# A change to a kernel

A Trainium2 kernel in raw Bass. Each change is traced through the code before it is run; then its result is given, and at the end why.

## The inputs

From the reference program:

~~~python
kernel_name = 'mk_flamingo_gated_d1_seqx_r4_635fb9'
~~~

The reference program's inputs, by name, type and shape:

~~~text
x: float32 [32, 128, 512]
ctx_512: float32 [32, 128, 128]
g_xattn: float32 [1]
g_ffn: float32 [1]
L0_xattn_Wq: float32 [2048, 512]
L0_xattn_w_kc_q: float32 [16, 128, 384]
L0_xattn_w_kc_kv: float32 [16, 128, 128]
L0_xattn_W_qr: float32 [16, 384, 64]
L0_xattn_W_kr: float32 [16, 128, 64]
L0_xattn_Wo: float32 [512, 2048]
L0_ffn_router: float32 [512, 8]
L0_ffn_w_up_gate: float32 [8, 512, 704]
L0_ffn_w_down: float32 [8, 352, 512]
L0_ffn_shared_w_up_gate: float32 [512, 2816]
L0_ffn_shared_w_down: float32 [1408, 512]
~~~

## The kernel

This version passes the check below. Parts that the changes do not touch are left out, as marked.

~~~python
from contextlib import ExitStack
import concourse.bass as bass
from concourse import mybir
F32 = mybir.dt.float32
BF16 = mybir.dt.bfloat16
I32 = mybir.dt.int32
F16 = mybir.dt.float16
ALU = mybir.AluOpType
ACT = mybir.ActivationFunctionType
AX = mybir.AxisListType
P = 128
NB = 32
S = 128
D = 512
KT = D // P
H = 16
R = 64
DQ = 384
NPAIR = H // 2
UPB = 4
NU = NB * UPB
NG = NB // 2
EPS = 1e-5
RSQRT_SEED = float(0x5F3759DF)
RSQRT_OPS = 11
E = 8
I = 352
CAP = 1280
J = 1408
JT = J // P
SLICE = KT * 2 * P + D
PIECE = SLICE // 2
IT = 3
IW = [P, P, I - 2 * P]
XW = KT * 2 * I + IT * D
XPIECE = XW // 4
TPX = CAP // P
NS = E * TPX
IP = IT * P
TOKEN_MID = NB * S // 2
HI, LO = 0, 1
PASSES = ((HI, HI), (HI, LO), (LO, HI))
FIRST_STEP, LOOP_STEP, LOOPS, LAST_STEP = -24, 16, 5, 135
FFN_FIRST = 98
XS_STEP = 118
BODY = 16
def build(nc, x, kv_t, kv_n, gates, Wq, w_qk, W_qr, W_kr, w_kv, Wo_t, router, tables, w_shared, w_expert,
          route_const, token_ids, out):
    ctx = ExitStack()
    with ctx:
        def sem(name):
            return ctx.enter_context(nc.semaphore(name))
        def bank(name):
            return ctx.enter_context(nc.psum_tensor(name, [P, 512], F32))
        ARENA = 53200
        arena = ctx.enter_context(nc.sbuf_tensor("arena", [P, ARENA], F32))
        taken = [0]
        def words(n):
            at = taken[0]
            taken[0] += (n + 7) // 8 * 8
            assert taken[0] <= ARENA, taken[0]
            return arena[:, at:at + n]
        def halves(region):
            return region.bitcast(BF16)
        table_sb = words(4 * P)
        router_sb = words(KT * E).rearrange("p (t e) -> p t e", t=KT)
# ... lines 67 to 115 left out
        x_ln = words(2 * D).rearrange("p (b n) -> p b n", b=2)
        xn1_rows = [halves(words(D)).rearrange("p (l n) -> p l n", l=2) for _ in range(2)]
# ... lines 118 to 123 left out
        def xT2(b):
            region = xT2_region if b < NB - 1 else k_region[:, 5120:5888]
            return halves(region).rearrange("p (l t n) -> p l t n", l=3, t=KT)
# ... lines 127 to 153 left out
        def reuse(n, r=1):
            at = used[r]
            used[r] += n
            assert used[r] <= spare[r].shape[1], (used, spare[r].shape)
            return spare[r][:, at:at + n]
# ... lines 159 to 187 left out
        o_bank = [bank("o0"), bank("o1")]
        p_bank = bank("p_bank")
        m_bank = bank("m_bank")
        ab_bank = [score_bank[0], score_bank[1], o_bank[0], o_bank[1]]
        def piece_bank(q):
            return score_bank[1] if q % 2 == 1 and q < 6 else p_bank
# ... lines 194 to 198 left out
        x1_d = nc.dram_tensor("x1_d", [NB, S, D], F32, kind="Internal").ap()
        xn2_d = nc.dram_tensor("xn2_d", [NB * S, 2 * D], BF16, kind="Internal").ap()
        y_d = nc.dram_tensor("y_d", [8, S, D], F32, kind="Internal").ap()
        xrow_d = nc.dram_tensor("xrow_d", [E * CAP, D], F32, kind="Internal").ap()
# ... lines 203 to 225 left out
        xn1_hi, xn1_lo = sem("xn1_hi"), sem("xn1_lo")
        xT1_in = [sem("xT1_in0"), sem("xT1_in1")]
        lg_mm, lg_up, xn2_hi = sem("lg_mm"), sem("lg_up"), sem("xn2_hi")
# ... lines 229 to 234 left out
        y_in, y_out = sem("y_in"), sem("y_out")
        gu_mm, silu_done, h_mul, h_hi, h_lo = sem("gu_mm"), sem("silu_done"), sem("h_mul"), sem("h_hi"), sem("h_lo")
        acc_mm, y_done, comb_1, comb_2 = sem("acc_mm"), sem("y_done"), sem("comb_1"), sem("comb_2")
        route_step, masked, ranked, rank_up = sem("route_step"), sem("masked"), sem("ranked"), sem("rank_up")
# ... lines 239 to 253 left out
        def wait(eng, s, c, per, it):
            if it is None:
                if c > 0:
                    eng.wait_ge(s, c)
            else:
                assert c > 0
                eng.wait_ge(s, it * per + c)
        def at(c, per, it):
            return c if it is None else it * per + c
        def run_steps(eng, step, last=LAST_STEP):
            for k in range(-12, LOOP_STEP):
                step(k, None)
            with eng.Fori(0, LOOPS) as it:
                for k in range(LOOP_STEP, LOOP_STEP + BODY):
                    step(k, it)
            for k in range(LOOP_STEP + BODY * LOOPS, last + 1):
                step(k, None)
        def within(i, n):
            return 0 <= i < n
        def head_of(hg, h):
            return 8 * (hg // 2) + 2 * h + hg % 2
        def run_shared(eng, step):
            for v in range(22, 33):
                step(v, None)
            with eng.Fori(0, 2) as it:
                for v in range(33, 55):
                    step(v, it)
            for v in range(77, 89):
                step(v, None)
        def run_experts(eng, step, first=0, last=NS + 3):
            for k in range(first, 6):
                step(k, None)
            with eng.Fori(0, 3) as it:
                for k in range(6, 6 + 2 * TPX):
                    step(k, it)
            for k in range(6 + 6 * TPX, last):
                step(k, None)
        def attention_over(eng):
            for s, c in ((o_mm, NB), (x1_done, NB), (lg_mm, NB), (lg_up, NB), (xn2_ready, NB), (xn2_lo, NB),
                         (ropeN_step, 6 * NG)):
                eng.wait_ge(s, c)
            for p in range(2):
                for s in (x1_out, xn2_out):
                    eng.wait_ge(s[p], 16 * NB // 2)
        @block.sync
        def _(sp):
            def step(k, it):
                m = k % 8
                u = k + 3
                if within(u, NU):
                    wait(sp, share_lo, u + 1, 16, it)
                    if it is not None:
                        sp.sem_inc(turn_begun, 1)
                    sp.dma_start_transpose(pT[u % 4].rearrange("p l (h n) -> p (l h) n", h=4),
                                           share[u % 2].rearrange("p l n -> p (l n)")).then_inc(pT_in[u % 4], 16)
                if m == 1:
                    g = (k + 23) // 8
                    if within(g, NG):
                        wait(sp, ropeT_step, 5 * g, 10, it)
                        sp.dma_start(kvT_raw, kv_t[at(g, 2, it)]).then_inc(kvt_in, 16)
# ... lines 314 to 322 left out
                if m == 3:
                    g = k // 8 + 2
                    if within(g, NG):
                        for s in range(2):
                            wait(sp, xn1_lo, 2 * g + s + 1, 4, it)
                            if it is not None:
                                sp.sem_inc(turn_begun, 1)
                            sp.dma_start_transpose(
                                xT1[g % 2].rearrange("p l t n -> p (l t) n")[:, :, s * S:(s + 1) * S],
                                xn1_rows[s].rearrange("p l n -> p (l n)")).then_inc(xT1_in[g % 2], 16)
                if m == 4:
                    g = k // 8 + 3
                    if within(g, NG) and g > 0:
                        wait(sp, xn1_lo, 2 * g, 4, it)
                        sp.dma_start(x_ln, x_g[at(g, 2, it)]).then_inc(xln_in, 16)
                if m == 5:
                    g = k // 8 - 1
# ... lines 340 to 360 left out
            def turn_xn2(b, it):
                if within(b, NB):
                    wait(sp, lg_mm, b if b < NB - 1 else 0, 4, it)
                    if it is not None:
                        sp.sem_inc(turn_begun, 1)
                    sp.dma_start_transpose(xT2(b).rearrange("p l t n -> p (l t) n"),
                                           xn2_rows[b % 2].rearrange("p l n -> p (l n)")).then_inc(xT2_in[b % 2], 16)
# ... lines 368 to 370 left out
            def load_xs(g, it, parts=range(4)):
                for i in parts:
                    sp.dma_start_transpose(xs[g % 2].rearrange("p l t n -> p (l t) n")[:, :, i * S:(i + 1) * S],
                                           xn2_g[at(g, 2, it), i * S:(i + 1) * S]).then_inc(xs_in[g % 2], 16)
            wo_h = Wo_t.rearrange("(h k) n -> h k n", h=H)
            def load_m(h):
                wait(sp, mf_lo, h - 3, 0, None)
                sp.dma_start(mf_ring[:, h % 4, 0:D], wo_h[h]).then_inc(wo_in[h % 4], 16)
                sp.dma_start(mf_ring[:, h % 4, D:], w_kv[h]).then_inc(wo_in[h % 4], 16)
            def load_wsh(n):
                sp.wait_ge(m_mm, H)
                wait(sp, wsh_lo, n - 2, 0, None)
                sp.dma_start(wsh_raw[:, n % 3, :], w_shared[n // 2, :, (n % 2) * PIECE:(n % 2 + 1) * PIECE])\
                    .then_inc(wsh_in[n % 3], 16)
            def load_wx(n, it):
                wait(sp, wx_lo, n - 1, 8, it)
                sp.dma_start(wx_raw[:, n % 2, :], w_x[at(n // 4, 2, it), n % 4]).then_inc(wx_in[n % 2], 16)
# ... lines 388 to 390 left out
            def load_a(c):
                heads = slice(4 * c, 4 * c + 4)
                sp.dma_start(wqk_sb[:, :, heads, :].rearrange("p t h k -> p t (h k)"), w_qk4[c]).then_inc(wa_in[c], 16)
                sp.dma_start(wqr_sb[:, :, heads, :].rearrange("p t h r -> p t (h r)"), W_qr4[c]).then_inc(wa_in[c], 16)
            load_a(0)
            sp.dma_start(x_ln, x_g[0]).then_inc(xln_in, 16)
            load_a(1)
            step(-23, None)
# ... lines 399 to 416 left out
            run_steps(sp, step, XS_STEP - 1)
            sp.wait_ge(scored, NU // 2 - 4)
            sp.wait_ge(pr_mm, 8 * NG)
            for p in range(2):
                sp.wait_ge(xn2_out[p], 16 * 2)
            for k in range(XS_STEP, LAST_STEP + 1):
                step(k, None)
                if k < XS_STEP + 4:
                    load_xs(0, None, [k - XS_STEP])
            sp.wait_ge(ct_mm, NU)
            turn_xn2(NB - 1, None)
            load_wsh(12)
# ... lines 429 to 485 left out
            def shared_step(v, it):
                g, m = v // JT, v % JT
                if v in (28, 32):
                    sp.wait_ge(y_out, 16 * (12 if v == 28 else 16))
                    sp.dma_start(y_sb, y_t[1] if v == 28 else x1_t[2]).then_inc(y_in, 16)
                if 24 <= v < 32:
                    t = v - 24
# ... lines 493 to 504 left out
            def store_out(t, c, it):
                wait(sp, comb_2, c + 1, 8, it)
                sp.dma_start(out[at(t, 8, it)], y_sb[:, t % 4, :]).then_inc(y_out, 16)
# ... lines 508 to 513 left out
        def _(pe):
            def step(k, it):
# ... lines 516 to 544 left out
                if within(u, NU) and u % 2 == 0:
                    g, b, hg = u // 8, u // 4, u % 4
                    wait(pe, exped, u, 16, it)
                    wait(pe, pr_lo, 6 if u == 0 else 8 * g + 2 * hg + 4, 16, it)
                    cols = slice((b % 2) * S, (b % 2 + 1) * S)
                    for i in range(4):
# ... lines 551 to 558 left out
                if within(q, 8 * NG):
                    g, j = q // 8, q % 8
                    wait(pe, pr_lo, q if q >= 6 else q - 1, 16, it)
                    if q in (0, 1):
                        pe.wait_ge(b_lo, 4 + 4 * q)
# ... lines 564 to 587 left out
            def misc(k, it):
                c = k // 8
                if k % 8 in (7, 1):
                    b = 2 * (c - 1) if k % 8 == 7 else 2 * c - 3
                    if within(b, NB - 2):
                        wait(pe, lg_up, b, 4, it)
                        route(b, m_bank, it)
            def route(b, bank, it):
                wait(pe, xT2_in[b % 2], 16 * (b // 2 + 1), 32, it)
                if b == 0:
                    pe.wait_ge(router_split, 5)
                for n in range(3 * KT):
                    mm = pe.matmul(bank[:, 0:3 * E], lhsT=xT2(b)[:, n // KT, n % KT, :],
                                   rhs=router_w[:, n % KT].rearrange("p w e -> p (w e)"),
                                   start=(n == 0), stop=(n == 3 * KT - 1))
                mm.then_inc(lg_mm, 1)
            def fuse_m(h):
                pe.wait_ge(mf_lo, h + 1)
                if h < 2:
                    pe.wait_ge(b_lo, 5 + h)
                else:
                    pe.wait_ge(m_lo, h - 1)
                for n, (a, w) in enumerate(PASSES):
                    mm = pe.matmul(o_bank[h % 2][:, :], lhsT=mf_w[:, h % 4, a, D:], rhs=mf_w[:, h % 4, w, 0:D],
                                   start=(n == 0), stop=(n == 2))
                mm.then_inc(m_mm, 1)
# ... lines 614 to 639 left out
            pe.wait_ge(const_in, 64)
            def gate_up(v, it, parts=(0, 1)):
                g, m = v // JT, v % JT
                wait(pe, h_mul, v - 1, 22, it)
                if m == 0:
                    wait(pe, xs_in[g % 2], 64 * (g // 2 + 1), 64, it)
                if g == 0:
                    pe.wait_ge(wsh_lo, 2 * (m + 1))
                for c in parts:
                    dst = (gate_bank, up_bank)[c][v % 2]
                    for n in range(3 * KT):
                        t, (a, w) = n // 3, PASSES[n % 3]
                        col = t * 2 * P + c * P
                        mm = pe.matmul(dst[:, :], lhsT=wsh[m][:, a, col:col + P], rhs=xs[g % 2][:, w, t, :],
                                       start=(n == 0), stop=(n == 3 * KT - 1))
                if 1 in parts:
                    mm.then_inc(gu_mm, 1)
            def down(v, it):
                g, m = v // JT, v % JT
                wait(pe, h_lo, v + 1, 22, it)
                for t in range(4):
                    if m == 0 and v > 0:
                        wait(pe, y_done, 4 * g - 3 + t, 8, it)
                    for n, (a, w) in enumerate(PASSES):
                        mm = pe.matmul(acc_bank[t][:, :], lhsT=hsh[v % 2][:, a, t * P:(t + 1) * P],
                                       rhs=wsh[m][:, w, KT * 2 * P:], start=(m == 0 and n == 0),
                                       stop=(m == JT - 1 and n == 2))
                    if v == 8 * JT - 1:
                        mm.then_inc(acc_mm, 1)
                if m == JT - 1 and v < 8 * JT - 1:
                    mm.then_inc(acc_mm, 1)
            for k in range(-12, NU - 1):
                step(k, None)
            gate_up(0, None)
            step(NU - 1, None)
            for k in range(NU, LAST_STEP + 1):
                step(k, None)
            pe.wait_ge(lg_up, NB - 2)
            gate_up(1, None)
            gate_up(2, None, (0,))
            pe.wait_ge(x1_done, NB)
            for b in (NB - 2, NB - 1):
                route(b, o_bank[b % 2], None)
            pe.wait_ge(lg_up, NB)
            down(0, None)
            for v in range(22):
                if v == 4:
                    pe.wait_ge(masked, 1)
                    pe.wait_ge(h_mul, 3)
                    pe.matmul(gate_bank[0][:, 0:N8], lhsT=route_sb[:, 0:P], rhs=mask32, start=True, stop=True)
                    pe.matmul(gate_bank[0][:, N8:2 * N8], lhsT=route_sb[:, P:2 * P], rhs=mask32,
                              start=True, stop=True).then_inc(ranked, 1)
                    down(3, None)
                    pe.wait_ge(rank_up, 1)
                if v == 14:
                    pe.wait_ge(h_mul, 13)
                    pe.wait_ge(onehots, 8)
                    for n in range(2 * NB):
                        mm = pe.matmul(gate_bank[0][:, 0:NS], lhsT=low_is[:, n // NB, n % NB, :],
                                       rhs=high_is[:, n // NB, n % NB, :], start=(n == 0), stop=(n == 2 * NB - 1))
                    mm.then_inc(slots_mm, 1)
                    down(13, None)
                    pe.wait_ge(slots_up, 1)
                if v == 2:
                    gate_up(2, None, (1,))
                if v > 2:
                    gate_up(v, None)
                if v not in (0, 1, 4, 14):
                    down(v - 1, None)
            down(21, None)
            pe.wait_ge(h_mul, 22)
            pe.wait_ge(y_done, 8)
            def expert_step(k, it):
                if within(k, NS):
                    expert_gate_up(k, it)
                if within(k - 2, NS):
                    expert_down(k - 2, it)
            def expert_gate_up(i, it):
                e = i // TPX
                if i % TPX == 0:
# ... lines 720 to 729 left out
            def expert_down(i, it):
                e = i // TPX
                wait(pe, hxT_in[i % 4], 16 * (i // 4 + 1), 80, it)
                wait(pe, xo_up, i - 1, 20, it)
                for j in range(IT):
                    for n, (a, w) in enumerate(PASSES):
                        col = KT * 2 * I + j * D
                        mm = pe.matmul(xd_bank[i % 2][:, :], lhsT=hxT[i % 4][0:IW[j], a, j, :],
                                       rhs=wx[e % 2][0:IW[j], w, col:col + D], start=(j == 0 and n == 0),
                                       stop=(j == IT - 1 and n == 2))
                mm.then_inc(xd_mm, 1)
            run_experts(pe, expert_step, 0, NS)
            pe.wait_ge(xmul, NS - 1)
            gate_up(22, None)
            for k in range(NS, NS + 2):
                expert_step(k, None)
            pe.wait_ge(xmul, NS)
            pe.wait_ge(xo_up, NS)
            def shared_step(v):
                if v < 88:
                    gate_up(v, None)
                down(v - 1, None)
            for v in range(23, 89):
                shared_step(v)
        @block.scalar
        def _(act):
            def step(k, it):
                m = k % 8
                u = k + 4
                if within(u, NU):
                    wait(act, normed, u + 1, 16, it)
                    wait(act, pT_in[(u - 2) % 4], 16 * ((u - 2) // 4 + 1), 64, it)
                    act.copy(share[u % 2][:, HI, :], prob[:, u % 4].rearrange("p h n -> p (h n)"))\
                        .then_inc(share_hi, 1)
                c = k // 8
                if m in (5, 6):
                    b = 2 * (c - 1) + m - 5
                    if within(b, NB):
                        wait(act, xn2_rest, b + 1, 4, it)
                        act.copy(xn2_rows[b % 2][:, 1, :], xn2[:, b % 2, :]).then_inc(xn2_mid, 1)
                if m in (4, 5):
                    b = 2 * (c - 1) + m - 4
                    if within(b, NB):
                        wait(act, xn2_ready, b + 1, 4, it)
                        wait(act, xn2_out[b % 2], 16 * (b // 2), 32, it)
                        wait(act, xT2_in[b % 2], 16 * (b // 2), 32, it)
                        act.copy(xn2_rows[b % 2][:, HI, :], xn2[:, b % 2, :]).then_inc(xn2_hi, 1)
                if m == 2 and within(c + 2, NG):
                    g = c + 2
                    wait(act, xT1_in[(g - 1) % 2], 32 * ((g - 1) // 2 + 1), 32, it)
                    for s in range(2):
                        wait(act, xn1_ready, 2 * g + s + 1, 4, it)
                        act.copy(xn1_rows[s][:, HI, :], x_ln[:, s, :]).then_inc(xn1_hi, 1)
                if k % 2 == 1:
                    exps(k + 6, it)
                u = k + 2
                if within(u, NU):
                    wait(act, ct_mm, u + 1, 16, it)
                    act.copy(cT[u % 2][:, HI].rearrange("p h n -> p (h n)"), ctx_bank[u % 2][:, :]).then_inc(ct_hi, 1)
                if k % 2 == 0:
                    exps(k + 6, it)
                upper_piece(k + 12, it)
                if -12 <= k < -4:
                    for h in (2 * (k + 12), 2 * (k + 12) + 1):
                        act.wait_ge(m_mm, h + 1)
                        act.copy(M_w[:, HI, h, :], o_bank[h % 2][:, :]).then_inc(m_hi, 1)
                    for h in (2 * (k + 12) + 4, 2 * (k + 12) + 5):
                        if h < H:
                            upper_mf(h)
                if it is None and (k - FFN_FIRST) % 2 == 0 and within((k - FFN_FIRST) // 2, 12):
                    split_wsh((k - FFN_FIRST) // 2)
            def exps(u, it):
                if within(u, NU):
                    wait(act, maxed, u + 1, 16, it)
                    for h in range(4):
                        mm = act.activation(prob[:, u % 4, h, :], score_bank[u % 2][:, h * S:(h + 1) * S], ACT.Exp,
                                            bias=neg_max[:, u % 4, h:h + 1], accum_out=den[:, u % 4, h:h + 1])
                    mm.then_inc(exped, 1)
            def upper_mf(h):
                act.wait_ge(wo_in[h % 4], 32 * (h // 4 + 1))
                wait(act, m_mm, h - 3, 0, None)
                act.copy(mf_w[:, h % 4, HI, :], mf_ring[:, h % 4, :]).then_inc(mf_hi, 1)
            def upper_piece(q, it):
                if within(q, 8 * NG):
                    wait(act, pr_mm, q + 1, 16, it)
                    g, j = q // 8, q % 8
                    jp = slice(2 * (j // 2), 2 * (j // 2) + 2)
                    dst = (qT, kT)[j % 2][g % 2]
                    if q == 9:
                        act.wait_ge(b_mm, 4)
                    act.copy(dst[:, HI, jp, :],
                             piece_bank(q)[:, :].rearrange("p (m n) -> p m n", m=2)).then_inc(pr_hi, 1)
            def split_wsh(n):
                act.wait_ge(wsh_in[n % 3], 16 * (n // 3 + 1))
                act.copy(wsh[n // 2][:, HI, (n % 2) * PIECE:(n % 2 + 1) * PIECE], wsh_raw[:, n % 3, :])\
                    .then_inc(wsh_hi, 1)
            def split_wx(n, it):
                e, r = n // 4, n % 4
                wait(act, wx_in[n % 2], 16 * (n // 2 + 1), 64, it)
                if r == 0:
                    wait(act, xd_mm, TPX * (e - 1), 2 * TPX, it)
                act.copy(wx[e % 2][:, HI, r * XPIECE:(r + 1) * XPIECE], wx_raw[:, n % 2, :]).then_inc(wx_hi, 1)
            def upper_a(half):
                act.wait_ge(a_mm, half + 1)
                act.copy(A_w[:, HI, 8 * half:8 * half + 8, :].rearrange("p h r -> p (h r)"),
                         ab_bank[half][:, :]).then_inc(a_hi, 1)
            def upper_wq(h):
                if h % 4 == 0:
                    act.wait_ge(wq_in[h // 4], 16)
                act.copy(Wq_w[h // 8][:, HI, h % 8, :], Wq_sb[:, h, :]).then_inc(wq_hi, 1)
            def upper_b(n):
                act.wait_ge(b_mm, n + 1)
                act.copy(B_w[:, HI, n % KT, (n // KT) * 512:(n // KT + 1) * 512],
                         ab_bank[(n + 2) % 4][:, :]).then_inc(b_hi, 1)
# ... lines 844 to 852 left out
                upper_b(n)
            for h in range(4):
                upper_mf(h)
            act.wait_ge(kr_in, 16)
            act.copy(Kr_w[:, HI, :], kr_stage).then_inc(kr_hi, 1)
            act.wait_ge(const_in, 64)
            act.activation(tanh_sb, gate_sb, ACT.Tanh).then_inc(tanh_done, 1)
            for n in range(4, 8):
                upper_b(n)
            def silu_step(v, it):
                wait(act, gu_mm, v + 1, 22, it)
                act.activation(silu[v % 2], gate_bank[v % 2][:, :], ACT.Silu).then_inc(silu_done, 1)
            run_steps(act, step)
            silu_step(0, None)
            silu_step(1, None)
            attention_over(act)
            for v in range(1, 22):
                if v == 4:
                    act.wait_ge(ranked, 1)
                    act.copy(rt_rank, gate_bank[0][:, 0:N8])
                    act.copy(rt_count, gate_bank[0][:, N8:2 * N8]).then_inc(rank_up, 1)
                if v > 1:
                    silu_step(v, None)
                if v < 6:
                    split_wsh(10 + 2 * v)
                    split_wsh(11 + 2 * v)
                if v == 3:
                    act.wait_ge(gap_done, 1)
# ... lines 881 to 885 left out
            def expert_step(k, it):
                e = (k - 2) // TPX + 1
                if k >= 2 and e < E and (k - 2) % TPX in (0, 2, 4, 6):
                    split_wx(4 * e + (k - 2) % TPX // 2, it)
                if within(k, NS):
                    wait(act, xgate_mm, k + 1, 20, it)
                    act.activation(silu[k % 2][:, 0:I], gate_bank[k % 2][:, 0:I], ACT.Silu).then_inc(xsilu, 1)
                i = k - 2
                if within(i, NS):
                    wait(act, xd_mm, i + 1, 20, it)
                    wait(act, xo_out[i % 4], 16 * (i // 4), 80, it)
                    act.copy(xo[:, i % 4, :], xd_bank[i % 2][:, :]).then_inc(xo_up, 1)
# ... lines 898 to 901 left out
            def shared_step(v, it):
                if 22 < v < 88:
                    silu_step(v, it)
            run_shared(act, shared_step)
        @block.vector
        def _(dve):
            def lower(dst, src, hi):
                return dve.tensor_tensor(dst, src, hi, ALU.subtract)
            def step(k, it):
# ... lines 911 to 913 left out
                def links(*which):
                    if m in (0, 1) and (within(g2, NG) or within(g1, NG)):
                        for i in which:
                            rsqrt_link(i, g2, g1, it)
                if m == 0:
                    if within(g2, NG):
                        wait(dve, stat2, 2 * g2 + 2, 4, it)
                    if within(g1, NG):
                        wait(dve, stat1, 2 * g1 + 2, 4, it)
                u = k + 5
                if within(u, NU):
                    wait(dve, exped, u + 1, 16, it)
                    dve.reciprocal(rden[:, u % 4, :], den[:, u % 4, :]).then_inc(inverted, 1)
                links(*((1,) if m == 0 else ()))
                if k % 2 == 1:
                    row_max(k + 6, it)
                u = k + 4
                if within(u, NU):
                    wait(dve, share_hi, u + 1, 16, it)
                    lower(share[u % 2][:, LO, :], prob[:, u % 4].rearrange("p h n -> p (h n)"),
                          share[u % 2][:, HI, :]).then_inc(share_lo, 1)
                if k % 4 == 3 and within(k // 4, NB):
# ... lines 936 to 938 left out
                    if b == 0:
                        dve.wait_ge(tanh_done, 1)
                    dve.scalar_tensor_tensor(out=x1[b % 4], in0=o_bank[b % 2][:, :], scalar=tanh_sb[:, 0:1],
                                             in1=x1[b % 4], op0=ALU.mult, op1=ALU.add).then_inc(x1_done, 1)
                u = k + 2
                if within(u, NU):
                    wait(dve, ct_hi, u + 1, 16, it)
                    lower(cT[u % 2][:, LO].rearrange("p h n -> p (h n)"), ctx_bank[u % 2][:, :],
                          cT[u % 2][:, HI].rearrange("p h n -> p (h n)")).then_inc(ct_lo, 1)
                links(*((2, 3) if m == 0 else (6,)))
                if k % 2 == 0:
                    row_max(k + 6, it)
                if m == 2 and within(c + 2, NG):
                    for s in range(2):
                        wait(dve, xn1_hi, 2 * (c + 2) + s + 1, 4, it)
                        lower(xn1_rows[s][:, LO, :], x_ln[:, s, :], xn1_rows[s][:, HI, :]).then_inc(xn1_lo, 1)
                if m == 4:
                    norm_2(1, g2, g1, it)
                q = k + 12
                if within(q, 8 * NG):
                    wait(dve, pr_hi, q + 1, 16, it)
                    g, j = q // 8, q % 8
                    jp = slice(2 * (j // 2), 2 * (j // 2) + 2)
                    dst = (qT, kT)[j % 2][g % 2]
                    lower(dst[:, LO, jp, :], piece_bank(q)[:, :].rearrange("p (m n) -> p m n", m=2),
                          dst[:, HI, jp, :]).then_inc(pr_lo, 1)
                links(*((4, 5) if m == 0 else (7, 8, 9, 10, 11)))
                if m == 1:
                    norm_1(g1, it)
                if m == 3:
                    norm_2(0, g2, g1, it)
                if -12 <= k < -4:
                    for h in (2 * (k + 12), 2 * (k + 12) + 1):
                        dve.wait_ge(m_hi, h + 1)
                        lower(M_w[:, LO, h, :], o_bank[h % 2][:, :], M_w[:, HI, h, :]).then_inc(m_lo, 1)
                if m in (0, 2):
                    b = 2 * c - 4 if m == 0 else 2 * c - 3
                    if within(b, NB - 2):
                        logits_of(b, m_bank, it)
                if k % 4 == 3 and within(k // 4, NB):
                    b = k // 4
                    wait(dve, x1_done, b + 1, 4, it)
                    dve.bn_stats(stats[:, b % 2, :], x1[b % 4]).then_inc(stat2, 1)
                if m == 6 and within(c + 3, NG):
                    g = c + 3
                    wait(dve, xln_in, 16 * (g + 1), 32, it)
                    for s in range(2):
                        dve.bn_stats(stats[:, 2 + s, :], x_ln[:, s, :]).then_inc(stat1, 1)
            def logits_of(b, bank, it):
                wait(dve, lg_mm, b + 1, 4, it)
                parts = bank[:, 0:3 * E].rearrange("p (w e) -> p e w", w=3)
                dve.tensor_reduce(logits[:, b, :] if it is None else logits[:, bass.ds(at(b, 4, it), 1), :],
                                  parts if it is None else parts.unsqueeze(1), AX.X, ALU.add).then_inc(lg_up, 1)
            def row_max(u, it):
                if within(u, NU):
                    wait(dve, scored, u // 2 + 1, 8, it)
                    dve.tensor_reduce(neg_max[:, u % 4, :], score_bank[u % 2][:, :].rearrange("p (h n) -> p h n", h=4),
                                      AX.X, ALU.max, negate=True).then_inc(maxed, 1)
            def rsqrt_link(i, g2, g1, it):
                has2, has1 = within(g2, NG), within(g1, NG)
                cols = slice(0 if has2 else 2, 4 if has1 else 2)
                v, y, n = var_eps[:, cols], rstd[:, cols], newton[:, cols]
                if i == 1:
                    for j in range(cols.start, cols.stop):
                        ins = dve.bn_aggr(mean_var[:, j, :], stats[:, j, :])
                    ins.then_inc(rsqrt_step, 1)
                    return
                wait(dve, rsqrt_step, RSQRT_OPS * g1 + i - 1, 2 * RSQRT_OPS, it)
                if i == 2:
# ... lines 1008 to 1022 left out
                elif i == 10:
                    ins = dve.scalar_tensor_tensor(out=n, in0=n, scalar=-0.5 * 0.375 ** 3, in1=y,
                                                   op0=ALU.mult, op1=ALU.mult)
                else:
                    ins = dve.scalar_tensor_tensor(out=y, in0=n, scalar=1.5 * 0.375, in1=y,
                                                   op0=ALU.add, op1=ALU.mult)
                ins.then_inc(rsqrt_step, 1)
            def norm_1(g1, it):
                if within(g1, NG):
                    wait(dve, rsqrt_step, RSQRT_OPS * (g1 + 1), 2 * RSQRT_OPS, it)
                    for s in range(2):
                        dve.tensor_scalar(x_ln[:, s, :], x_ln[:, s, :], mean_var[:, 2 + s, 0:1],
                                          rstd[:, 2 + s:3 + s], ALU.subtract, ALU.mult).then_inc(xn1_ready, 1)
            def norm_2(s, g2, g1, it):
                if within(g2, NG):
                    b = 2 * g2 + s
                    wait(dve, rsqrt_step, RSQRT_OPS * (g1 + 1), 2 * RSQRT_OPS, it)
                    wait(dve, xn2_lo, b - 1, 4, it)
                    dve.tensor_scalar(xn2[:, s, :], x1[b % 4], mean_var[:, s, 0:1], rstd[:, s:s + 1],
                                      ALU.subtract, ALU.mult).then_inc(xn2_ready, 1)
            def lower_a(half):
                dve.wait_ge(a_hi, half + 1)
                lower(A_w[:, LO, 8 * half:8 * half + 8, :].rearrange("p h r -> p (h r)"), ab_bank[half][:, :],
                      A_w[:, HI, 8 * half:8 * half + 8, :].rearrange("p h r -> p (h r)")).then_inc(a_lo, 1)
            def lower_wq(h):
                dve.wait_ge(wq_hi, h + 1)
                lower(Wq_w[h // 8][:, LO, h % 8, :], Wq_sb[:, h, :], Wq_w[h // 8][:, HI, h % 8, :])\
                    .then_inc(wq_lo[0], 1)
            def lower_b(n):
                dve.wait_ge(b_hi, n + 1)
                cols = slice((n // KT) * 512, (n // KT + 1) * 512)
                lower(B_w[:, LO, n % KT, cols], ab_bank[(n + 2) % 4][:, :], B_w[:, HI, n % KT, cols]).then_inc(b_lo, 1)
            for k in range(FIRST_STEP, -14):
                step(k, None)
# ... lines 1057 to 1065 left out
            dve.wait_ge(kr_hi, 1)
            lower(Kr_w[:, LO, :], kr_stage, Kr_w[:, HI, :]).then_inc(kr_lo, 1)
            for n in range(4, 8):
                lower_b(n)
# ... lines 1070 to 1079 left out
            def hidden(v, it):
                wait(dve, silu_done, v + 1, 22, it)
                dve.tensor_tensor(h32[v % 2], silu[v % 2], up_bank[v % 2][:, :], ALU.mult).then_inc(h_mul, 1)
                wait(dve, h_mul, v + 1, 22, it)
                dve.tensor_copy(hsh[v % 2][:, HI, :], h32[v % 2]).then_inc(h_hi, 1)
                wait(dve, h_hi, v + 1, 22, it)
                lower(hsh[v % 2][:, LO, :], h32[v % 2], hsh[v % 2][:, HI, :]).then_inc(h_lo, 1)
            def add_shared(g, it):
                if g < 7:
                    wait(dve, acc_mm, g + 1, 2, it)
                wait(dve, y_in, 16 * (g + 1 if it is None and g < 2 else g + 3), 32, it)
                for t in range(4):
                    if g == 7:
                        dve.wait_ge(comb_2, 28 + t + 1)
                        dve.wait_ge(acc_mm, 8 + t)
                    dve.scalar_tensor_tensor(out=y_sb[:, t, :], in0=acc_bank[t][:, :], scalar=tanh_sb[:, 1:2],
                                             in1=y_sb[:, t, :], op0=ALU.mult, op1=ALU.add).then_inc(y_done, 1)
# ... lines 1097 to 1110 left out
            def link(ins):
                links[0] += 1
                ins.then_inc(route_step, 1)
                dve.wait_ge(route_step, links[0])
            def tiles(v):
                return v.unsqueeze(2).broadcast_to([P, NB, E])
            def per(v):
                return v.rearrange("p (b e) -> p b e", e=E)
# ... lines 1119 to 1166 left out
            def low_hot(r):
                c, rows = r // 2, slice(r % 2 * 16, r % 2 * 16 + 16)
                dve.tensor_tensor(low_is[:, c, rows, :], ramp_up[:, 0:P].unsqueeze(1).broadcast_to([P, 16, P]),
                                  slot_low[:, c, rows].unsqueeze(2).broadcast_to([P, 16, P]),
                                  ALU.is_equal).then_inc(onehots, 1)
            def high_hot(r):
                c, rows = r // 2, slice(r % 2 * 16, r % 2 * 16 + 16)
                link(dve.tensor_tensor(high_is[:, c, rows, :],
                                       ramp_up[:, 0:NS].unsqueeze(1).broadcast_to([P, 16, NS]),
                                       slot_high[:, c, rows].unsqueeze(2).broadcast_to([P, 16, NS]), ALU.is_equal))
                dve.tensor_tensor(high_is[:, c, rows, :], high_is[:, c, rows, :],
                                  token_sb[:, rows].unsqueeze(2).broadcast_to([P, 16, NS]),
                                  ALU.mult).then_inc(onehots, 1)
            ramp_up = route_sb[:, 2 * P + E:]
            hidden(0, None)
            hidden(1, None)
            for b in (NB - 2, NB - 1):
                logits_of(b, o_bank[b % 2], None)
            def lower_wsh(n):
                dve.wait_ge(wsh_hi, n + 1)
                cols = slice((n % 2) * PIECE, (n % 2 + 1) * PIECE)
                lower(wsh[n // 2][:, LO, cols], wsh_raw[:, n % 3, :], wsh[n // 2][:, HI, cols]).then_inc(wsh_lo, 1)
            attention_over(dve)
            choose()
            lower_wsh(12)
            lower_wsh(13)
            for v in range(2, 22):
                hidden(v, None)
                if v < 6:
                    lower_wsh(10 + 2 * v)
# ... lines 1197 to 1214 left out
            def expert_step(k, it):
                if within(k, NS):
                    wait(dve, xsilu, k + 1, 20, it)
                    wait(dve, xup_mm, k + 1, 20, it)
                    dve.tensor_tensor(h32[k % 2][:, 0:I], silu[k % 2][:, 0:I], up_bank[k % 2][:, 0:I],
                                      ALU.mult).then_inc(xmul, 1)
                    wait(dve, xmul, k + 1, 20, it)
                    wait(dve, hxT_in[(k - 2) % 4], 16 * ((k - 2) // 4 + 1), 80, it)
                    dve.tensor_copy(h_rows[k % 2][:, HI, 0:I], h32[k % 2][:, 0:I]).then_inc(xhh, 1)
                    wait(dve, xhh, k + 1, 20, it)
                    lower(h_rows[k % 2][:, LO, 0:I], h32[k % 2][:, 0:I], h_rows[k % 2][:, HI, 0:I]).then_inc(xhl, 1)
            for i in range(2):
                dve.memset(h_rows[i][:, :, I:IP], 0.0).then_inc(pad_zero, 1)
            dve.wait_ge(pad_zero, 2)
            run_experts(dve, expert_step)
            def shared_step(v, it):
                g, m = v // JT, v % JT
                if v < 88:
                    hidden(v, it)
                if m == 0 and g > 2:
                    add_shared(g - 1, it)
                if v >= 84 and v < 88:
                    add_experts(28 + v - 84, None)
                if 24 <= v < 32:
                    add_experts(v - 24, None)
                if v >= 34 and 1 <= m <= 4:
                    add_experts(4 * (g - 1) + m - 1, it)
            run_shared(dve, shared_step)
        @block.gpsimd
        def _(pool):
            tab = table_sb.rearrange("p (i n) -> p i n", i=4)
            def both(t):
                return tab[:, t, :].unsqueeze(1).broadcast_to([P, 2, P])
            def step(k, it):
                m = k % 8
                c = k // 8
                if -12 <= k < -6:
                    lower_mf(2 * (k + 12) + 4)
                    lower_mf(2 * (k + 12) + 5)
                u = k + 5
                if within(u, NU):
                    wait(pool, inverted, u + 1, 16, it)
                    pool.tensor_tensor(prob[:, u % 4], prob[:, u % 4],
                                       rden[:, u % 4, :].unsqueeze(2).broadcast_to([P, 4, S]),
                                       ALU.mult).then_inc(normed, 1)
                if m in (5, 6):
                    b = 2 * (c - 1) + m - 5
                    if within(b, NB):
                        wait(pool, xn2_mid, b + 1, 4, it)
                        pool.tensor_tensor(xn2_rows[b % 2][:, 2, :], xn2[:, b % 2, :], xn2_rows[b % 2][:, 1, :],
                                           ALU.subtract).then_inc(xn2_lo, 1)
                if m in (4, 5):
                    b = 2 * (c - 1) + m - 4
                    if within(b, NB):
                        wait(pool, xn2_hi, b + 1, 4, it)
                        pool.tensor_tensor(xn2[:, b % 2, :], xn2[:, b % 2, :], xn2_rows[b % 2][:, HI, :],
                                           ALU.subtract).then_inc(xn2_rest, 1)
                if m == 0 and within(c + 2, NG):
                    g = c + 2
                    raw = kvT_raw.rearrange("p r (b n) -> p r b n", b=2)
                    a, b = (r.rearrange("p (b n) -> p b n", b=2) for r in (rope_a, rope_b))
                    base = 5 * g
                    def link(ins, i):
                        ins.then_inc(ropeT_step, 1)
                        wait(pool, ropeT_step, base + i, 10, it)
                    wait(pool, kvt_in, 16 * (g + 1), 32, it)
                    wait(pool, pr_mm, 8 * (g - 1), 16, it)
                    wait(pool, ropeN_step, max(6 * (g - 3) + 6, 0), 12, it)
                    link(pool.tensor_tensor(a, raw[:, 0], both(0), ALU.mult), 1)
                    link(pool.tensor_tensor(b, raw[:, 1], both(1), ALU.mult), 2)
                    link(pool.tensor_tensor(kvT[g % 2][:, HI, :], rope_a, rope_b, ALU.add), 3)
                    link(pool.tensor_tensor(a, a, b, ALU.add), 4)
                    link(pool.tensor_tensor(kvT[g % 2][:, LO, :], rope_a, kvT[g % 2][:, HI, :], ALU.subtract), 5)
                if m == 1 and within((k + 7) // 8, NG):
                    g = (k + 7) // 8
                    a, b = (r.rearrange("p (b n) -> p b n", b=2) for r in (rope_a, rope_b))
                    base = 6 * g
                    def link(ins, i):
                        ins.then_inc(ropeN_step, 1)
                        wait(pool, ropeN_step, base + i, 12, it)
                    wait(pool, kvn_in, 16 * (g + 1), 32, it)
                    wait(pool, ct_mm, 8 * (g - 1), 16, it)
                    hf = P // 2
                    link(pool.tensor_tensor(a, kvN_raw, both(2), ALU.mult), 1)
                    link(pool.tensor_tensor(b[:, :, 0:hf], kvN_raw[:, :, hf:P],
                                            tab[:, 3, 0:hf].unsqueeze(1).broadcast_to([P, 2, hf]), ALU.mult), 2)
                    link(pool.tensor_tensor(b[:, :, hf:P], kvN_raw[:, :, 0:hf],
                                            tab[:, 3, hf:P].unsqueeze(1).broadcast_to([P, 2, hf]), ALU.mult), 3)
                    link(pool.tensor_tensor(kvN[g % 2][:, HI], a, b, ALU.add), 4)
                    link(pool.tensor_tensor(a, a, b, ALU.add), 5)
                    link(pool.tensor_tensor(kvN[g % 2][:, LO], a, kvN[g % 2][:, HI], ALU.subtract), 6)
                if it is None and (k - FFN_FIRST) % 2 == 0 and within((k - FFN_FIRST) // 2, 12):
                    lower_wsh((k - FFN_FIRST) // 2)
            def lower_mf(h):
                pool.wait_ge(mf_hi, h + 1)
                pool.tensor_tensor(mf_w[:, h % 4, LO, :], mf_ring[:, h % 4, :], mf_w[:, h % 4, HI, :],
                                   ALU.subtract).then_inc(mf_lo, 1)
            def lower_wsh(n):
                pool.wait_ge(wsh_hi, n + 1)
                cols = slice((n % 2) * PIECE, (n % 2 + 1) * PIECE)
                pool.tensor_tensor(wsh[n // 2][:, LO, cols], wsh_raw[:, n % 3, :], wsh[n // 2][:, HI, cols],
                                   ALU.subtract).then_inc(wsh_lo, 1)
            pool.memset(one, 1.0).then_inc(zeroed, 1)
# ... lines 1318 to 1321 left out
            for h in range(1, H, 2):
                pool.wait_ge(wq_hi, h + 1)
                pool.tensor_tensor(Wq_w[h // 8][:, LO, h % 8, :], Wq_sb[:, h, :], Wq_w[h // 8][:, HI, h % 8, :],
                                   ALU.subtract).then_inc(wq_lo[1], 1)
            for h in range(4):
# ... lines 1327 to 1329 left out
            def wait_first(s, c, per, it, i):
                wait(pool, s, c, per, it)
                if it is not None:
                    pool.tensor_tensor(waited[:, i:i + 1], one, one, ALU.add)
            attention_over(pool)
            def lower_wx(n, it):
                e, cols = n // 4, slice((n % 4) * XPIECE, (n % 4 + 1) * XPIECE)
                wait(pool, wx_hi, n + 1, 8, it)
                pool.tensor_tensor(wx[e % 2][:, LO, cols], wx_raw[:, n % 2, :], wx[e % 2][:, HI, cols],
                                   ALU.subtract).then_inc(wx_lo, 1)
            pool.wait_ge(routed, 2)
            pool.wait_ge(slots_up, 1)
            def gather(i, it):
                e = i // TPX
                wait_first(xgT_in[i % 4], 16 * (i // 4), 80, it, i % (2 * TPX))
                if i % TPX == 0:
                    cols = at(TPX * e, 2 * TPX, it)
                    pool.tensor_copy(ids[:, e % 2, :], slot_tokens[:, cols:cols + TPX] if it is None else
                                     slot_tokens[:, bass.ds(cols, TPX)]).then_inc(ids_now, 1)
                    wait_first(ids_now, e + 1, 2, it, 2 * TPX + e % 2)
                pool.indirect_dma_start(
                    out=xg[i % 4], out_offset=None, in_=xn2_d,
                    in_offset=bass.IndirectOffsetOnAxis(ap=ids[:, e % 2, i % TPX:i % TPX + 1], axis=0))\
                    .then_inc(xg_in[i % 4], 16)
            def expert_step(k, it):
                e = (k - 2) // TPX + 1
                if k >= 2 and e < E and (k - 2) % TPX in (0, 2, 4, 6):
                    lower_wx(4 * e + (k - 2) % TPX // 2, it)
                if within(k + 4, NS):
                    gather(k + 4, it)
# ... lines 1360 to 1364 left out
            def gather_rows(s, it):
                wait_first(comb_2, 4 * s, 8, it, 2 * TPX + 2 + s % 2)
                cols = at(4 * s, 8, it)
                src = lambda v: (v[:, cols:cols + 4, :] if it is None else v[:, bass.ds(cols, 4), :])
                pool.tensor_copy(weight_now.rearrange("p (b c) -> p b c", c=2), src(weight_of))
                pool.tensor_copy(slot_now.rearrange("p (b c) -> p b c", c=2), src(slot_of)).then_inc(now_done, 1)
                wait_first(now_done, s + 1, 2, it, 2 * TPX + 4 + s % 2)
                for i in range(8):
                    pool.indirect_dma_start(out=r_sb[:, i, :], out_offset=None, in_=xrow_d,
                                            in_offset=bass.IndirectOffsetOnAxis(ap=slot_now[:, i:i + 1], axis=0))\
                        .then_inc(r_in, 16)
            def shared_step(v, it):
                g, m = v // JT, v % JT
                if v in (22, 28):
                    gather_rows(0 if v == 22 else 1, None)
                if v == 32:
                    gather_rows(2, None)
                if v >= 34 and m == 5 and g < 8:
                    gather_rows(g, it)
# ... lines 1384 to 1387 left out
def kernel(**inputs):
# ... lines 1389 to 1427 left out
    args = [nc.dram_tensor(k, a.shape, mybir.dt.from_np(a.dtype), kind="ExternalInput").ap()
            for k, a in arrays.items()]
    out = nc.dram_tensor("result", (NB, S, D), F32, kind="ExternalOutput").ap()
# ... lines 1431 to 1434 left out
~~~

## The check

Each version is built for the chip and then run in the instruction-level simulator with its race detector on. The run must end, and the outputs must be finite and agree with the reference within bounds. A version can fail by a data race, a semaphore race, a deadlock, NaN or inf, wrong values, a read of memory that it has not written, or a refusal by the build. The simulator fills memory that was never written with NaN and refuses most reads of bytes that still belong to an earlier tile.

## Change 1, to the kernel above

~~~diff
--- before.py
+++ after.py
@@ -42,7 +42,7 @@
 PASSES = ((HI, HI), (HI, LO), (LO, HI))
 FIRST_STEP, LOOP_STEP, LOOPS, LAST_STEP = -24, 16, 5, 135
 FFN_FIRST = 98
-XS_STEP = 118
+XS_STEP = 121
 BODY = 16
 def build(nc, x, kv_t, kv_n, gates, Wq, w_qk, W_qr, W_kr, w_kv, Wo_t, router, tables, w_shared, w_expert,
           route_const, token_ids, out):
@@ -270,6 +270,8 @@
                 step(k, None)
         def within(i, n):
             return 0 <= i < n
+        def last_route(b):
+            return p_bank[:, (b % 2) * P:]
         def head_of(hg, h):
             return 8 * (hg // 2) + 2 * h + hg % 2
         def run_shared(eng, step):
@@ -678,10 +680,13 @@
             gate_up(1, None)
             gate_up(2, None, (0,))
             pe.wait_ge(x1_done, NB)
+            down(0, None)
+            gate_up(2, None, (1,))
+            pe.wait_ge(silu_done, 2)
             for b in (NB - 2, NB - 1):
-                route(b, o_bank[b % 2], None)
+                route(b, last_route(b), None)
+            down(1, None)
             pe.wait_ge(lg_up, NB)
-            down(0, None)
             for v in range(22):
                 if v == 4:
                     pe.wait_ge(masked, 1)
@@ -700,11 +705,9 @@
                     mm.then_inc(slots_mm, 1)
                     down(13, None)
                     pe.wait_ge(slots_up, 1)
-                if v == 2:
-                    gate_up(2, None, (1,))
                 if v > 2:
                     gate_up(v, None)
-                if v not in (0, 1, 4, 14):
+                if v not in (0, 1, 2, 4, 14):
                     down(v - 1, None)
             down(21, None)
             pe.wait_ge(h_mul, 22)
@@ -786,9 +789,12 @@
                 if within(u, NU):
                     wait(act, ct_mm, u + 1, 16, it)
                     act.copy(cT[u % 2][:, HI].rearrange("p h n -> p (h n)"), ctx_bank[u % 2][:, :]).then_inc(ct_hi, 1)
+                if m == 2:
+                    upper_piece(k + 12, it)
                 if k % 2 == 0:
                     exps(k + 6, it)
-                upper_piece(k + 12, it)
+                if m != 2:
+                    upper_piece(k + 12, it)
                 if -12 <= k < -4:
                     for h in (2 * (k + 12), 2 * (k + 12) + 1):
                         act.wait_ge(m_mm, h + 1)
@@ -862,9 +868,13 @@
             def silu_step(v, it):
                 wait(act, gu_mm, v + 1, 22, it)
                 act.activation(silu[v % 2], gate_bank[v % 2][:, :], ACT.Silu).then_inc(silu_done, 1)
-            run_steps(act, step)
+            run_steps(act, step, NU)
             silu_step(0, None)
+            for k in range(NU + 1, LAST_STEP - 1):
+                step(k, None)
             silu_step(1, None)
+            for k in range(LAST_STEP - 1, LAST_STEP + 1):
+                step(k, None)
             attention_over(act)
             for v in range(1, 22):
                 if v == 4:
@@ -948,10 +958,6 @@
                 links(*((2, 3) if m == 0 else (6,)))
                 if k % 2 == 0:
                     row_max(k + 6, it)
-                if m == 2 and within(c + 2, NG):
-                    for s in range(2):
-                        wait(dve, xn1_hi, 2 * (c + 2) + s + 1, 4, it)
-                        lower(xn1_rows[s][:, LO, :], x_ln[:, s, :], xn1_rows[s][:, HI, :]).then_inc(xn1_lo, 1)
                 if m == 4:
                     norm_2(1, g2, g1, it)
                 q = k + 12
@@ -962,6 +968,10 @@
                     dst = (qT, kT)[j % 2][g % 2]
                     lower(dst[:, LO, jp, :], piece_bank(q)[:, :].rearrange("p (m n) -> p m n", m=2),
                           dst[:, HI, jp, :]).then_inc(pr_lo, 1)
+                if m == 2 and within(c + 2, NG):
+                    for s in range(2):
+                        wait(dve, xn1_hi, 2 * (c + 2) + s + 1, 4, it)
+                        lower(xn1_rows[s][:, LO, :], x_ln[:, s, :], xn1_rows[s][:, HI, :]).then_inc(xn1_lo, 1)
                 links(*((4, 5) if m == 0 else (7, 8, 9, 10, 11)))
                 if m == 1:
                     norm_1(g1, it)
@@ -985,7 +995,7 @@
                     for s in range(2):
                         dve.bn_stats(stats[:, 2 + s, :], x_ln[:, s, :]).then_inc(stat1, 1)
             def logits_of(b, bank, it):
-                wait(dve, lg_mm, b + 1, 4, it)
+                wait(dve, lg_mm, b + 1 if b < NB - 2 else NB, 4, it)
                 parts = bank[:, 0:3 * E].rearrange("p (w e) -> p e w", w=3)
                 dve.tensor_reduce(logits[:, b, :] if it is None else logits[:, bass.ds(at(b, 4, it), 1), :],
                                   parts if it is None else parts.unsqueeze(1), AX.X, ALU.add).then_inc(lg_up, 1)
@@ -1181,7 +1191,7 @@
             hidden(0, None)
             hidden(1, None)
             for b in (NB - 2, NB - 1):
-                logits_of(b, o_bank[b % 2], None)
+                logits_of(b, last_route(b), None)
             def lower_wsh(n):
                 dve.wait_ge(wsh_hi, n + 1)
                 cols = slice((n % 2) * PIECE, (n % 2 + 1) * PIECE)
@@ -1285,8 +1295,8 @@
                     link(pool.tensor_tensor(kvT[g % 2][:, HI, :], rope_a, rope_b, ALU.add), 3)
                     link(pool.tensor_tensor(a, a, b, ALU.add), 4)
                     link(pool.tensor_tensor(kvT[g % 2][:, LO, :], rope_a, kvT[g % 2][:, HI, :], ALU.subtract), 5)
-                if m == 1 and within((k + 7) // 8, NG):
-                    g = (k + 7) // 8
+                if m == 3 and within((k + 5) // 8, NG):
+                    g = (k + 5) // 8
                     a, b = (r.rearrange("p (b n) -> p b n", b=2) for r in (rope_a, rope_b))
                     base = 6 * g
                     def link(ins, i):
~~~

### Trace

1. The hunks in order.
- `XS_STEP` 118→121: sp issues the four `load_xs(0, ...)` parts at k=121..124.
- `last_route(b)`: `p_bank` columns from 0 or 128.
- PE tail: `down(0)`, the up half of `gate_up(2)`, a `silu_done` ≥ 2 wait, routes 30 and 31 into `p_bank`, `down(1)`, then `lg_up` ≥ 32. The v==2 pieces leave the loop.
- ACT: at m==2 `upper_piece` goes before `exps`. `silu_step(0)` goes after step 128 and `silu_step(1)` after step 133.
- DVE: the `xn1_lo` block moves after the piece's `lower`. `logits_of` waits 32 for b≥30 and reads `last_route(b)`.
- Pool: the ropeN block moves from m==1 to m==3.

2. xs load. `run_steps(sp, step, XS_STEP - 1)` ends at 120, and `range(121, 136)` continues. Parts 0..3 go at 121..124, so `xs_in[0]` reaches 64. PE needs that in `gate_up(0)`, after its step 126. Could sp at 121..124 need PE step 127 or later? The transposes there are u=124..127, needing `share_lo` up to 128. That comes from DVE step 123 and ACT step 123 (`normed` 128, from `exps(127)` at ACT step 121). Printed sp blocks at m=1,3,4 are out of range in g. Lines 314-322 are left out. No cycle is visible. Loading later only strengthens release of the old bytes.

3. ACT trips. `run_steps(act, step, NU)` ends with `range(96, 129)`, so step 128 is included. Then 129..133, then 134 and 135: none lost or doubled.

4. Can `silu_step(0)` block? It needs `gu_mm` 1, given by PE before step 127. PE up to 126 needs ACT's earlier work: the last `exps` at 121, `share` at 123, `ct_hi` at 124. All precede. It closes.

5. Can `silu_step(1)` block? It needs `gu_mm` 2, after PE step 135 and `lg_up` ≥ 30. Route 29 is at PE k=129 (b=2*16-3), its logits at DVE k=130. The xn2 work of b=29 on ACT is at k=125 and 126. ACT steps 134/135 carry only `xn2_mid` of b=31, which route 29 does not use. No cycle.

6. Does PE's `silu_done` ≥ 2 wait close a circle? ACT reaches `silu_step(1)` after step 133, which needs `xn2_ready` 32, `xn2_rest` 31 and `xT2_in[1]` 240 (b=29). DVE's norm of b=31 at k=132 needs `xn2_lo` 30. None needs routes 30/31. After `silu_step(1)`, ACT step 134 gives `xn2_mid` 32, Pool gives `xn2_lo` 32, sp turns b=31, and route(31) passes. DVE needs `silu_done` 2 for `hidden(1)`, then waits `lg_mm` 32. `down(1)` needs `h_lo` 2, from `hidden(1)`, before those logits. No deadlock.

7. `p_bank` as route target. Its last piece, q=127, is lowered at DVE step 115. In the FFN phase it belongs to some gate/up slot, and those aliases are left out. `gate_up(1)` stands behind `lg_up` ≥ 30, which guards `m_bank`, so `m_bank` is in the slot-1 pair. `gate_up(0)` runs earlier, when the score banks are drained. `p_bank` is then most naturally the other slot-1 bank. If it is `gate_bank[1]`, its reader is `silu_step(1)`, and `silu_done` ≥ 2 closes it. If it were `up_bank[1]`, `hidden(1)` would still be reading it, a race. The wait fits the gate bank; the defining line is not printed.

8. Two routes in one bank. Route 31's `start` clears has_written bits over the bank, not data, as the Trainium skill's PSUM page states. Route 30 is already complete in columns 0..23; route 31 fills 128..151. DVE reads only after `lg_mm` 32, so no PE write meets a DVE read there. The next write to a slot-1 bank is `gate_up(3)`, behind `lg_up` ≥ 32. Closed.

9. `down(0)` before the routes. It writes `acc_bank[0..3]`, which may include the o and ctx banks. `x1_done` 32 shows the o reads are over, and `h_lo` 1 puts it after all DVE steps, the `ct_lo` reads included. The routes no longer use `o_bank`, so its accumulator bits survive. `gate_up(2, None, (1,))` writes `up_bank[0]`, guarded by `h_mul` 1, and raises `gu_mm` to 3 once.

10. Loop bookkeeping. Downs: 0 and 1 before the loop, v=3 gives 2, v=4 gives 3, v=5 gives 4. `gate_up(3)` comes at v=3. Complete and in order; v=2 does nothing.

11. ACT m==2 order. At k=-6, `upper_piece(6)` precedes `exps(0)`. Could PE's piece k+12 wait on `exps(k+6)`? Scores wait `exped` ≥ u with u even. A pair u=k+6 needs `exped` k+6, already given by `exps(k+5)`. A pair u=k+8 ahead of the piece would need `exps(k+7)`, which would have blocked the former order too. Piece 6 uses `p_bank`, not the score bank. Closed.

12. DVE `xn1_lo` move. At k=8c+2 the piece is q=8c+14, of g=c+1, while `xn1` is for g=c+2: independent. The sp transpose of it waits `xn1_lo` and reads it at m==3. Closed.

13. Pool ropeN. Formerly k=8g-7, now 8g-5: g=0 at -5, g=1 at 3, g=15 at 115. In the loop, 19 gives g=3 and 27 gives g=4, as 17 and 25 did, so the 12-per-trip counts hold. `ct_hi` of u=8g is taken at ACT 8g-2, so `kvN[g]` is still in time. Before it Pool needs `inverted` 8g+1, from `exps(8g)` at ACT 8g-6, which uses scores only. RopeT at m==0 needs ropeN only of g-3, long done. `rope_a` and `rope_b` stay ordered by the links' own waits. The sp kvn load is left out, but its natural guard, the previous group's ropeN, moves two steps within ample slack.

14. Earlier silu writes. `silu[0]` is now written before ACT steps 129..135. If it shares bytes with attention buffers, what orders it? `gu_mm` 1 now implies sp passed k=124, so `share_lo` is 128 and all `prob` reads are over; the `XS_STEP` move supplies precisely that. `silu[1]` is behind all PE steps and `lg_up` 30, but no longer behind `xn2_mid` 32. Where the silu buffers lie is left out, so a residual data-race risk stays.

15. Weighing. No printed line yields a deadlock, wrong count or lost block. The riskiest new access is route 30's write to `p_bank`, closed by `pe.wait_ge(silu_done, 2)` provided that bank is `gate_bank[1]`. Next is the early `silu[0]` write, covered through `gu_mm` 1. The forecast is a pass, with a data race as the main alternative.

Verdict before the run: it passes the check (chance of passing: 69 in 100).

### Result

The version passed the check. It also gave the right result on a Trainium2 chip.

## Why change 1 passed

A near version failed with a data race:

~~~text
PsumBankConflict: PSUM bank conflict (core 0): DVE READ(p_bank) and the earlier PE WRITE(p_bank) both use PSUM bank 6, partitions 0-31, and nothing orders them: the earlier instruction is PE instruction #6132 and engine DVE is only synchronized with PE instructions through #6120.
Prior Instruction I-8571 :  PE Matmult out=[dt.float32@p_bank_set+128:[[512, 128], [1, 24]]] in=[dt.bfloat16@arena_set+1160:[[106400, 128], [1, 24]], dt.bfloat16@arena_set+39680:[[106400, 128], [1, 128]]] start_tensor_calc=False stop_tensor_calc=True tile_size=(128, 128) tile_position=(0, 0)  update:S[lg_mm]++1
[cut]
~~~

From that version to this one:

~~~diff
--- before.py
+++ after.py
@@ -996,5 +996,5 @@
                         dve.bn_stats(stats[:, 2 + s, :], x_ln[:, s, :]).then_inc(stat1, 1)
             def logits_of(b, bank, it):
-                wait(dve, lg_mm, b + 1, 4, it)
+                wait(dve, lg_mm, b + 1 if b < NB - 2 else NB, 4, it)
                 parts = bank[:, 0:3 * E].rearrange("p (w e) -> p e w", w=3)
                 dve.tensor_reduce(logits[:, b, :] if it is None else logits[:, bass.ds(at(b, 4, it), 1), :],
~~~

The easiest break is the new sharing of `p_bank`. Both late routes now write it: route 30 at column 0, route 31 at column 128 through `last_route`. The Trainium skill's PSUM page decides this: two engines may not use one bank and quadrant at once, even at disjoint columns. DVE must therefore not read route 30's logits while PE is writing route 31's.

`wait(dve, lg_mm, b + 1 if b < NB - 2 else NB, 4, it)` keeps that order. Both late reads wait for `lg_mm` 32, raised only by route 31's last matmul. PE's next gate/up write, `gate_up(3)`, follows `lg_up` ≥ 32.

The near version waited `b + 1` = 31 for b = 30. Its message fits: DVE was synchronized through PE #6120, while #6132, which updates `lg_mm`, wrote `p_bank_set+128`. The gap of 12 is route 31's `3 * KT` matmuls, so #6120 is likely route 30's last. The message names bank 6, partitions 0-31. In the kernel before the change the old wait sufficed, because the late routes used `o_bank[b % 2]`, two different banks.

At the other end, `pe.wait_ge(silu_done, 2)` stands before the routes' first write. Which FFN bank shares `p_bank` is not printed, and dropping that wait was not run.

The trace in hindsight. Step 8 decided it: "DVE reads only after `lg_mm` 32, so no PE write meets a DVE read there". Step 15 ranked route 30's write first, whereas the near run failed on the read beside route 31's write. Step 7 guessed that `p_bank` is the slot-1 gate bank, step 9 which banks `acc_bank` covers, step 13 the guard of the kvn load, and step 14 left open where `silu` lies. The pass shows that the checker found no race in these places. It does not show the layout itself.

To carry over. When two results that had separate PSUM banks move into one bank and quadrant, check that the other engine's first read waits for the last matmul into that bank, not only for the matmul that made its own columns, or that the later matmuls into it wait for that read.
